# A change to a kernel

A Trainium2 kernel in raw Bass. Each change is traced through the code before it is run; then its result is given, and at the end why.

## The inputs

The reference program's inputs, by name, type and shape:

~~~text
x: float32 [1, 128, 256]
ctx_1024: float32 [1, 12544, 256]
mask_BxSxS2_bf0: bool [1, 128, 12544]
L0_xattn_Wq: float32 [256, 256]
L0_xattn_bq: float32 [256]
L0_xattn_Wk: float32 [256, 256]
L0_xattn_bk: float32 [256]
L0_xattn_Wv: float32 [256, 256]
L0_xattn_bv: float32 [256]
L0_attn_Wqvk: float32 [256, 768]
L0_attn_Wo: float32 [256, 256]
L0_ffn_w_gate: float32 [768, 256]
L0_ffn_w_up: float32 [768, 256]
L0_ffn_w_down: float32 [256, 768]
~~~

## The kernel

This version passes the check below. Parts that the changes do not touch are left out, as marked.

~~~python
import concourse.bass as bass
from concourse import mybir
from contextlib import ExitStack
H = 16
HD = 16
D = H * HD
Q = 128
SK = 12544
F = 768
P = 128
DC = D // P
KT = SK // P
T = 7
NB = KT // T
BK = T * P
HK = BK // 2
HT = H // DC
PR = H // 2
SLOTS = 3
STRIDE = SLOTS + 1
SR = 96
VW = HD + 1
TILE_ROWS = P // 4
PAIR_ROWS = P // 2
MAX_ROWS = (32, 96)
NG = H // 2
PIECES = 4
UP = (6, 8)
GROUPS = [range(g + w * UP[0], g + UP[0] + w * UP[1]) for g in range(0, T * PR, sum(UP)) for w in range(2)]
UNITS = len(GROUPS)
SLOTS_P = 4
V_TILES = [range(t, min(t + 2, T)) for t in range(0, T, 2)]
NV = len(V_TILES)
PROJECTIONS = (("k", 0, 0), None, ("v", 0), None, ("k", 0, 1), None, ("v", 1), None,
               ("k", 1, 0), None, ("v", 2), None, ("k", 1, 1), None, ("v", 3), None)
ROOT_GUESS = 1597463007.0
LEAST = -3.0e38
MAGIC = 12582912.0
EPS = 1e-5
BIG = -float(2 ** 60)
BLOCK = 32
FT = F // P
FH = F // 2
LAG = NG // 2
PREPARE_SLOT = 9
WARM_FIRST = 9
WARM_OPEN = 2
WARM_FOLD = 23
WARM_PASS = 5
WARM_SELF = (0, 0, 0, 1)
WARM = (14, 10, 8, 10, 14, 18, 6, 2)
def perceiver_layer(nc: bass.Bass, x_d, ctx_d, maskn_d, maskt_d, wqn_d, wqr_d, bqn_d, bqr_d, wk_d, bk_d, wv_d, bv_d,
                    wqvk_d, wo_d, wgate_d, wup_d, wdown_d, eye_d, headmask_d, pairmask_d, causal_d, out_d):
    f32, f32r, bf16 = mybir.dt.float32, mybir.dt.float32r, mybir.dt.bfloat16
    i32, u8 = mybir.dt.int32, mybir.dt.uint8
    ALU, ACT, AX = mybir.AluOpType, mybir.ActivationFunctionType, mybir.AxisListType
    k_hi_d = nc.dram_tensor("k_hi_scratch", [NB, DC, P, BK], f32, kind="Internal").ap()
    k_lo_d = nc.dram_tensor("k_lo_scratch", [NB, DC, P, BK], f32, kind="Internal").ap()
    v_d = nc.dram_tensor("v_scratch", [NB, P, T * H * VW], f32, kind="Internal").ap()
    with ExitStack() as stack_of_contexts:
        enter = stack_of_contexts.enter_context
        def sb(name, shape, dt=f32):
            return enter(nc.sbuf_tensor(name, shape, dt))
        def sem(name):
            return enter(nc.semaphore(name))
# ... lines 66 to 71 left out
        WN = 3 * DC * F
# ... lines 73 to 80 left out
        middle = sb("middle", [P, 4 * 8 * Q])
# ... lines 82 to 98 left out
        eye = sb("eye", [P, P])
# ... lines 100 to 111 left out
        x2 = sb("x2", [P, D])
        x3 = sb("x3", [P, D])
        xn = sb("xn", [P, D])
        xt = sb("xt", [P, DC, Q])
        block_max = sb("block_max", [P, H, 4])
        row_max, run_max = block_max[:, :, 2], block_max[:, :, 3]
        peak = sb("peak", [P, 2])
        stats = sb("stats", [P, 24])
        small = sb("small", [P, 16])
        parity_mask = sb("parity_mask", [P, 2])
        magic = sb("magic", [P, 3])
# ... lines 123 to 127 left out
        ps_a = enter(nc.psum_tensor("ps_a", [P, 7, 512], f32))
        ps_k = enter(nc.psum_tensor("ps_k", [P, 512], f32))
        ps_v = ps_a[:, 6, :]
        UNIT_BANK = (0, UP[0] // 2)
        attended = ps_k[:, :]
        ps_x = ps_a[:, 4, :]
        flipped_banks = (ps_a[:, 4, :], ps_a[:, 5, :], ps_v, ps_k[:, :])
        turn_banks = (ps_v, ps_a[:, 5, :], ps_k[:, :], ps_a[:, 0, :])
        wk_in, wv_in, w_high, eyes_set = sem("wk_in"), sem("wv_in"), sem("w_high"), sem("eyes_set")
        x_in, eye_in, wqn_in, bq_in, masks_in, rows_in = (
            sem(n) for n in ("x_in", "eye_in", "wqn_in", "bq_in", "masks_in", "rows_in"))
# ... lines 139 to 163 left out
        normed, transposed, transposed_copied = sem("normed"), sem("transposed"), sem("transposed_copied")
# ... lines 165 to 172 left out
        variance_ready, root_ready = sem("variance_ready"), sem("root_ready")
        wv_ready, wv_turned, wv_copied, wo_done = sem("wv_ready"), sem("wv_turned"), sem("wv_copied"), sem("wo_done")
        peak_ready, peak_spread = sem("peak_ready"), sem("peak_spread")
        ffn_projected, gate_ready, sig_ready = sem("ffn_projected"), sem("gate_ready"), sem("sig_ready")
        up_scale_ready, up_shifted, up_clipped, up_unshifted, both_scales_ready, up_scaled = (
            sem(n) for n in ("up_scale_ready", "up_shifted", "up_clipped", "up_unshifted", "both_scales_ready", "up_scaled"))
        o_ready, o_turned, o0_copied, o1_copied, down_done, result_ready = (
            sem(n) for n in ("o_ready", "o_turned", "o0_copied", "o1_copied", "down_done", "result_ready"))
        dve_steps = sem("dve_steps")
        s_probs_t = middle[:, H * Q:2 * H * Q].rearrange("p (j n q) -> p j n q", j=4, n=4)
        w_blocks = w_raw.rearrange("p (n b) -> p n b", b=BLOCK)
        ffn_wt = w_raw[:, DC * F:].rearrange("p (w c o) -> p w c o", w=2, c=DC)
        eye_4 = down_w[:, 0:STRIDE * P]
        down_wt = down_w[:, :].rearrange("p (t o) -> p t o", t=FT)
# ... lines 187 to 190 left out
        up_q, gate_q = late[:, 0:F], late[:, F:2 * F]
        sig = late[:, 2 * F:3 * F]
        qr = v_in[:, 0:PR * Q].rearrange("p (a q) -> p a q", a=PR)
        qh = v_in[:, PR * Q:2 * PR * Q].rearrange("p (a q) -> p a q", a=PR)
        hidden = late[:, 3 * F:4 * F]
        hidden_t = middle[:, 0:F].rearrange("p (t q) -> p t q", t=FT)
        def first_piece(tile, n):
            c, half = n % 2, slice(n // 2 * HK, (n // 2 + 1) * HK)
            return tile[:, c, half]
        def group_heads(u):
            m, e, n = u // 4, u // 2 % 2, u % 2
            rows = ((2, 3), (0, 1)) if n == 0 else ((0, 1), (2, 3))
            return [[(j, m * HT + 2 * j + e) for j in part] for part in rows]
        def copied_rows(u):
            return running[:, 2 * (u ^ 1):2 * (u ^ 1) + 2, :]
        def pair_scores(u, w):
            bank = w * (2 + 2 * (u % 2))
            return ps_a[:, bank:bank + 2, 0:HK]
        def cell(u, k, ab):
            if UP[u % 2] == 8:
                return 2 * ab + k // 4, k % 4
            if ab == 0:
                return (1, k) if k < 2 else (0, k - 2)
            return (2, k) if k < 4 else (1, k - 2)
        def max_rows(ab, part):
            row, a = MAX_ROWS[ab], part * PR // 2
            return (q_stack[row:row + 1, a:a + PR // 2, ab, :],
                    ps_a[row:row + 1, 3 + 2 * part:5 + 2 * part, :].rearrange("p n (a b q) -> p (n a) b q", a=2, b=2)[:, :, ab, :])
        def scored_in(slot):
            u = slot // 2
            return (1, u + LAG) if u < LAG else (0, u - LAG)
        block = enter(nc.Block())
        @block.sync
        def _(sp):
            sp.dma_start(x0[:], x_d).then_inc(x_in, 16)
            sp.dma_start(eye[:], eye_d).then_inc(eye_in, 16)
            sp.dma_start(w_kv[:, 0:DC * D], wk_d.rearrange("p c n -> p (c n)")).then_inc(wk_in, 16)
            for n in range(2):
                half = slice(n * HK, (n + 1) * HK)
                sp.dma_start(ctx_t.rearrange("p (c k) -> p c k", c=DC)[:, :, half], ctx_d[0][:, :, half]).then_inc(first_in[n], 16)
            sp.dma_start(w_kv[:, DC * D:], wv_d.rearrange("p c n -> p (c n)")).then_inc(wv_in, 16)
            sp.dma_start(wqn[:], wqn_d).then_inc(wqn_in, 16)
# ... lines 233 to 248 left out
            def load(s, par):
                sp.wait_ge(ctx_split, (s - 1) * PIECES)
                sp.dma_start(ctx_bufs[par], ctx_d[s]).then_inc(ctx_in[par], 16)
            def store_keys(s, par, m):
                sp.wait_ge(hi_ready, (s * DC + m + 1) * 2)
                sp.dma_start(k_hi_d[s, m], k_hi[:, par, m, :].bitcast(f32)).then_inc(hi_stored[par][m], 16)
                sp.wait_ge(lo_ready, (s * DC + m + 1) * 2)
                sp.dma_start(k_lo_d[s, m], k_lo[:, m, :].bitcast(f32)).then_inc(lo_stored[m], 16)
            def store_values(s, par):
                sp.wait_ge(v_evacuated, s * NV + NV)
                sp.dma_start(v_d[s], v_new[:, par].rearrange("p t h w -> p (t h w)")).then_inc(v_stored[par], 16)
# ... lines 260 to 266 left out
            def load_keys(b, par):
                for m in range(DC):
                    for slot in range(1, STRIDE):
                        src = (k_lo_d if slot == 2 else k_hi_d)[b, m]
                        sp.dma_start(k_stack[slot::STRIDE, par, m * PR // 2:(m + 1) * PR // 2, :].bitcast(f32),
                                     src.rearrange("(p r) k -> r p k", r=2 * HD)).then_inc(stack_in[par], 16)
            def load_values(b, par):
                sp.dma_start(v_in[:, par * T * H * VW:(par + 1) * T * H * VW], v_d[b]).then_inc(v_back[par], 16)
            def wait_keys_stored(b):
                for m in range(DC):
                    sp.wait_ge(hi_stored[b][m], 16)
                    sp.wait_ge(lo_stored[m], 16 * (b + 1))
# ... lines 279 to 322 left out
            def split_context(s, par, first):
                for n in range(PIECES):
                    pool.wait_ge(ctx_hi_ready, s * PIECES + n + 1)
                    if not first:
                        pool.wait_ge(run_taken, (s - 2) * NG + LAG + 2 * n)
                    c, half = n // 2, slice(n % 2 * HK, (n % 2 + 1) * HK)
                    nc.gpsimd.tensor_tensor(ctx_lo[:, par, c, half], ctx_bufs[par][:, c * BK:(c + 1) * BK][:, half],
                                            ctx_hi[:, par, c, half].bitcast(f32), ALU.subtract).then_inc(ctx_split, 1)
            def load_rows(s, par, first):
                if not first:
                    pool.wait_ge(mask_in[par], (s - par) * 8)
                    pool.wait_ge(max_scored, (s - 1) * NG)
                pool.dma_start(mask_b[:, par, :], maskn_d[s].bitcast(u8)).then_inc(mask_in[par], 16)
            def spread_queries(ab):
                nc.gpsimd.tensor_scalar(q_stack[:, :, ab, :], qr, row_mask[:, ab:ab + 1], 1.0, ALU.mult,
                                        ALU.mult).then_inc(q_spread, 1)
                nc.gpsimd.tensor_scalar(qh, qr, row_mask[:, 2 + ab:3 + ab], 1.0, ALU.mult, ALU.mult).then_inc(q_spread, 1)
                pool.wait_ge(q_spread, 4 * ab + 1)
                nc.gpsimd.tensor_scalar(q_stack[:, :, ab, :], q_stack[:, :, ab, :].bitcast(f32), row_mask[:, 4:5], 1.0,
                                        ALU.mult, ALU.mult).then_inc(q_spread, 1)
                pool.wait_ge(q_spread, 4 * ab + 3)
                nc.gpsimd.tensor_tensor(q_stack[:, :, ab, :], q_stack[:, :, ab, :].bitcast(f32), qh,
                                        ALU.add).then_inc(q_spread, 1)
                pool.wait_ge(q_spread, 4 * ab + 4)
# ... lines 347 to 381 left out
        def _(act):
            def high_piece(s, par, n):
                c, half = n // 2, slice(n % 2 * HK, (n % 2 + 1) * HK)
                act.wait_ge(ctx_in[par], s * 8 + par * 8)
                nc.scalar.copy(ctx_hi[:, par, c, half], ctx_bufs[par][:, c * BK:(c + 1) * BK][:, half]).then_inc(ctx_hi_ready, 1)
            def root(nth):
                act.wait_ge(variance_ready, nth)
                nc.scalar.activation(small[:, 2:3], stats[:, 9:10], ACT.Sqrt, bias=magic[:, 2:3]).then_inc(root_ready, 1)
            def high_weights(part, arrived):
                act.wait_ge(arrived, 16)
                nc.scalar.copy(w_hi[:, part].rearrange("p c n -> p (c n)"),
                               w_kv[:, part * DC * D:(part + 1) * DC * D]).then_inc(w_high, 1)
            act.wait_ge(consts_set, 6)
            nc.scalar.activation(stats[:, 20:21], magic[:, 0:1], ACT.Sqrt)
            act.wait_ge(eye_in, 16)
            nc.scalar.copy(eye_4.rearrange("p (n s) -> p n s", s=STRIDE),
                           eye[:, :].unsqueeze(2).to_broadcast([P, P, STRIDE])).then_inc(eye_spread, 1)
            root(1)
            high_weights(0, wk_in)
            for n in range(PIECES):
                act.wait_ge(first_in[n // 2], 16)
                nc.scalar.copy(first_piece(ctx_hi[:, 0], n), first_piece(ctx_bufs[0].rearrange("p (c k) -> p c k", c=DC), n)
# ... lines 404 to 406 left out
            def evacuate_keys(s, par, m, n, first):
                act.wait_ge(k_projected, (s * DC + m) * 2 + n + 1)
                if not first and n == 0:
                    act.wait_ge(hi_stored[par][m], (s - par) * 8)
                nc.scalar.activation(k_hi[:, par, m, n * HK:(n + 1) * HK], ps_k[:, 0:HK], ACT.Identity,
                                     bias=bk[:, m:m + 1]).then_inc(hi_ready, 1)
            def evacuate_values(s, par, k):
                act.wait_ge(v_projected, s * NV + k + 1)
                tiles = V_TILES[k]
                nc.scalar.copy(v_new[:, par, tiles[0]:tiles[-1] + 1, :, 0:HD],
                               ps_v[:, 0:len(tiles) * D].rearrange("p (t h d) -> p t h d", t=len(tiles), h=H)
                               ).then_inc(v_evacuated, 1)
            def copy_scores(s, u):
                act.wait_ge(max_scored, s * NG + u + 1)
                if isinstance(s, int) and s == 0:
                    nc.scalar.copy(copied_rows(u), pair_scores(u, 0)).then_inc(run_taken, 1)
                else:
                    act.wait_ge(run_taken, s * NG + u - 1)
                    nc.scalar.copy(staged[:, u % 2], pair_scores(u, 0)).then_inc(max_copied, 1)
            def evacuate(s, par, first=False, ahead=2):
                if not (isinstance(s, int) and s < 2):
                    act.wait_ge(max_scored, (s - 1) * NG)
                    act.wait_ge(v_stored[par], (s - par) * 8)
                for slot, work in enumerate(PROJECTIONS):
                    if first and slot == PREPARE_SLOT:
                        act.wait_ge(causal_in, 16)
                        nc.scalar.copy(causal_b[:], causal[:]).then_inc(eyes_set, 1)
                    if slot % 2:
                        continue
# ... lines 436 to 478 left out
            for part in range(2):
                act.wait_ge(max_rows_ready, 2 * part + 2)
                nc.scalar.mul(*max_rows(0, part), 1.0).then_inc(first_rows_set, 1)
            for par in range(2):
                act.wait_ge(v_stored[par], 16 * NB // 2)
            with act.Fori(0, NB // 2) as i:
                for u in range(2 * UNITS):
# ... lines 486 to 489 left out
                    nc.scalar.activation(probs[u % SLOTS_P][:, 0:width],
                                         ps_a[:, UNIT_BANK[u % 2]:UNIT_BANK[u % 2] + UP[u % 2] // 2, :].rearrange("p a n -> p (a n)"),
                                         ACT.Exp).then_inc(exp_done, 1)
            nc.scalar.activation(stats[:, 20:21], magic[:, 0:1], ACT.Sqrt)
            root(2)
            nc.scalar.activation(stats[:, 21:22], magic[:, 1:2], ACT.Exp)
            act.wait_ge(k2_projected, 1)
            nc.scalar.copy(k2_t.rearrange("p m k -> p (m k)"), ps_v[:, 0:D]).then_inc(k2_copied, 1)
            act.wait_ge(v2_projected, 1)
            nc.scalar.copy(v2_sb[:, :, 0:HD], ps_a[:, 5, 0:D].rearrange("p (h d) -> p h d", h=H)).then_inc(v2_copied, 1)
            for j in range(4):
                act.wait_ge(self_lowered, j + 1)
                nc.scalar.activation(s_probs_t[:, j].rearrange("p n q -> p (n q)"), flipped_banks[j], ACT.Exp,
                                     scale=1.0 / D ** 0.5).then_inc(self_exp, 1)
            nc.scalar.activation(stats[:, 22:23], magic[:, 0:1], ACT.Sqrt)
            root(3)
            nc.scalar.activation(stats[:, 23:24], magic[:, 0:1], ACT.Sigmoid)
            act.wait_ge(gate_ready, 1)
            nc.scalar.activation(sig, gate_q, ACT.Sigmoid, scale=65536.0).then_inc(sig_ready, 1)
            act.wait_ge(up_scale_ready, 1)
            nc.scalar.activation(up_q.rearrange("p (n f) -> p n f", n=2), ps_a[:, 0:2, 0:FH], ACT.Identity,
                                 bias=magic[:, 0:1], scale=small[:, 13:14]).then_inc(up_shifted, 1)
            act.wait_ge(up_clipped, 1)
            nc.scalar.activation(up_q, up_q, ACT.Identity, bias=magic[:, 1:2]).then_inc(up_unshifted, 1)
            act.wait_ge(up_unshifted, 1)
            act.wait_ge(both_scales_ready, 1)
            nc.scalar.activation(up_q, up_q, ACT.Copy, scale=small[:, 14:15]).then_inc(up_scaled, 1)
            act.wait_ge(o_turned, 1)
            nc.scalar.activation(hidden_t[:, 0:3, :].rearrange("p t q -> p (t q)"), turn_banks[0][:, 0:3 * Q],
                                 ACT.Identity, bias=magic[:, 1:2]).then_inc(o0_copied, 1)
            act.wait_ge(result_ready, 1)
            act.dma_start(out_d, x3[:]).then_inc(out_stored, 16)
        @block.vector
        def _(dve):
            steps = [0]
            def link(instruction):
                steps[0] += 1
                instruction.then_inc(dve_steps, 1)
                dve.wait_ge(dve_steps, steps[0])
            def layernorm_by_root(nth, src):
                link(nc.vector.bn_stats(stats[:, 0:6], src))
                nc.vector.bn_aggr(stats[:, 8:10], stats[:, 0:6]).then_inc(variance_ready, 1)
                dve.wait_ge(variance_ready, nth)
                nc.vector.tensor_scalar(small[:, 1:2], stats[:, 9:10], EPS, -0.5, ALU.add, ALU.mult)
                dve.wait_ge(root_ready, nth)
                link(nc.vector.reciprocal(small[:, 3:4], small[:, 2:3]))
                link(nc.vector.tensor_scalar(small[:, 6:7], small[:, 3:4], small[:, 3:4], small[:, 1:2], ALU.mult, ALU.mult))
                link(nc.vector.tensor_scalar(small[:, 5:6], small[:, 6:7], 1.5, small[:, 3:4], ALU.add, ALU.mult))
                return nc.vector.tensor_scalar(xn[:], src, stats[:, 8:9], small[:, 5:6], ALU.subtract, ALU.mult)
            def copy_turned(nth, psum):
                dve.wait_ge(transposed, nth)
                nc.vector.tensor_copy(xt[:, :, :].rearrange("p c q -> p (c q)"), psum).then_inc(transposed_copied, 1)
            nc.vector.memset(row_mask[:], 0.0).then_inc(row_mask_clear, 1)
            dve.wait_ge(x_in, 16)
            layernorm_by_root(1, x0[:]).then_inc(normed, 1)
            copy_turned(1, ps_a[:, 0, 0:D])
            def low_piece(n):
                dve.wait_ge(ctx_hi_ready, n + 1)
                nc.vector.tensor_tensor(first_piece(ctx_lo[:, 0], n), first_piece(ctx_bufs[0].rearrange("p (c k) -> p c k", c=DC), n),
                                        first_piece(ctx_hi[:, 0], n).bitcast(f32), ALU.subtract).then_inc(ctx_split, 1)
            def low_weights(part):
                dve.wait_ge(w_high, part + 1)
                nc.vector.tensor_tensor(w_lo[:, part].rearrange("p c n -> p (c n)"), w_kv[:, part * DC * D:(part + 1) * DC * D],
                                        w_hi[:, part].rearrange("p c n -> p (c n)").bitcast(f32),
                                        ALU.subtract).then_inc(w_split, 1)
            low_piece(0)
            low_piece(1)
# ... lines 557 to 559 left out
            def low_keys(s, par, m, n):
                half = slice(n * HK, (n + 1) * HK)
                dve.wait_ge(hi_ready, (s * DC + m) * 2 + n + 1)
                if n == 0 and not (isinstance(s, int) and s == 0):
                    dve.wait_ge(lo_stored[m], s * 16)
                nc.vector.scalar_tensor_tensor(k_lo[:, m, half], ps_k[:, 0:HK], bk[:, m:m + 1],
                                               k_hi[:, par, m, half].bitcast(f32), ALU.add,
                                               ALU.subtract).then_inc(lo_ready, 1)
# ... lines 568 to 577 left out
            def ask_flag(n):
                dve.wait_ge(mask_all_in[n], 16)
                nc.vector.tensor_reduce(flag_f[:, n:n + 1], mask_all[:, n * SK // 8:(n + 1) * SK // 8], AX.X,
                                        ALU.max).then_inc(flag_asked, 1)
# ... lines 582 to 590 left out
            def maximum(s, par, u):
                known = isinstance(s, int)
                dve.wait_ge(max_scored, s * NG + u + 1)
                nc.vector.tensor_reduce(block_max[:, 2 * u:2 * u + 2, par], pair_scores(u, 1), AX.X, ALU.max).then_inc(max_taken, 1)
                if not (known and s == 0):
                    if u % LAG == 0:
                        dve.wait_ge(run_taken, (s - 1) * NG + LAG + u)
                    dve.wait_ge(max_copied, (s - 1) * NG + u + 1)
                    nc.vector.tensor_tensor(copied_rows(u), copied_rows(u), staged[:, u % 2], ALU.max).then_inc(run_taken, 1)
            def fold_block_maxima(s, par):
                dve.wait_ge(max_taken, s * NG + NG)
                dve.wait_ge(row_max_ready, s + 1)
                nc.vector.tensor_tensor(row_max, row_max, block_max[:, :, par], ALU.max).then_inc(row_max_ready, 1)
            def step(s, par, slots=range(0, H, 2)):
                for slot in slots:
                    work = PROJECTIONS[slot]
                    if work[0] == "k":
                        low_keys(s, par, work[1], work[2])
                    of_last, u = scored_in(slot)
                    maximum(s - of_last, (1 - par) if of_last else par, u)
                    if u == NG - 1:
                        fold_block_maxima(s - 1, 1 - par)
# ... lines 613 to 663 left out
            nc.vector.tensor_tensor(q2_split.rearrange("p e m q -> p e (m q)"),
                                    ps_a[:, 4, 0:D].unsqueeze(1).to_broadcast([P, 2, D]),
                                    parity_mask[:, :].unsqueeze(2).to_broadcast([P, 2, D]), ALU.mult).then_inc(q2_copied, 1)
            for j in range(4):
                dve.wait_ge(self_scored, 1)
                nc.vector.tensor_reduce(self_max[:, 4 * j:4 * j + 4], ps_a[:, j, :].rearrange("p (n k) -> p n k", n=4),
                                        AX.X, ALU.max, negate=True).then_inc(self_max_ready, 1)
            for half in range(2):
                dve.wait_ge(self_attended, half + 1)
                nc.vector.tensor_copy(sums_sb[:, half * D:(half + 1) * D], ps_a[:, half, half * D:(half + 1) * D]
                                      ).then_inc(self_copied, 1)
# ... lines 675 to 683 left out
            dve.wait_ge(wv_turned, 1)
            nc.vector.tensor_copy(xt[:, :, :].rearrange("p c q -> p (c q)"), ps_k[:, 0:D]).then_inc(wv_copied, 1)
            dve.wait_ge(wo_done, 1)
            link(nc.vector.tensor_tensor(x2[:], ps_x[:, 0:D], x1[:], ALU.add))
            def ask_peak(views):
                for n, view in enumerate(views):
                    last = nc.vector.tensor_reduce(peak[:, n:n + 1], view, AX.X, ALU.max, apply_absolute_value=True)
                last.then_inc(peak_ready, 1)
            def scales(nth, count, at):
                dve.wait_ge(peak_spread, nth)
                link(nc.vector.tensor_reduce(small[:, at:at + 1], ps_x[:, 0:count * P], AX.X, ALU.max))
                link(nc.vector.tensor_scalar(small[:, at:at + 1], small[:, at:at + 1], 1.0 / 32767.0, 1e-12,
                                             ALU.mult, ALU.max))
                return nc.vector.reciprocal(small[:, at + 1:at + 2], small[:, at:at + 1])
            def round_up_to_magic(dst, src, at):
                link(nc.vector.tensor_scalar(dst, src, small[:, at + 1:at + 2], MAGIC, ALU.mult, ALU.add))
                return nc.vector.tensor_scalar(dst, dst, MAGIC + 32767.0, MAGIC - 32768.0, ALU.min, ALU.max)
            link(layernorm_by_root(3, x2[:]))
            ask_peak([xn[:]])
            link(scales(1, 1, 8))
            round_up_to_magic(xn[:], xn[:], 8).then_inc(normed, 1)
            dve.wait_ge(transposed, 3)
            nc.vector.tensor_scalar(xt[:, :, :].rearrange("p c q -> p (c q)"), ps_k[:, 0:D], MAGIC, small[:, 8:9],
                                    ALU.subtract, ALU.mult).then_inc(transposed_copied, 1)
            up_ps, gate_ps = ps_a[:, 0:2, 0:FH], ps_a[:, 2:4, 0:FH]
            for n in range(2):
                dve.wait_ge(ffn_projected, n + 1)
                last = nc.vector.tensor_reduce(peak[:, n:n + 1], gate_ps[:, n, :], AX.X, ALU.max, apply_absolute_value=True)
            last.then_inc(peak_ready, 1)
            link(scales(2, 2, 8))
            link(nc.vector.tensor_scalar(small[:, 10:11], small[:, 8:9], 1.0 / 65536.0, None, ALU.mult))
            link(round_up_to_magic(gate_q.rearrange("p (n f) -> p n f", n=2), gate_ps, 8))
            nc.vector.tensor_scalar(gate_q, gate_q, MAGIC, small[:, 10:11], ALU.subtract, ALU.mult).then_inc(gate_ready, 1)
            dve.wait_ge(ffn_projected, 4)
            ask_peak([up_ps[:, n, :] for n in range(2)])
            dve.wait_ge(sig_ready, 1)
            link(nc.vector.tensor_scalar(sig, sig, 65536.0, MAGIC, ALU.mult, ALU.add))
            scales(3, 2, 12).then_inc(up_scale_ready, 1)
            link(nc.vector.tensor_scalar(sig, sig, MAGIC + 65535.0, MAGIC, ALU.min, ALU.subtract))
            link(nc.vector.scalar_tensor_tensor(hidden, sig, 0.0, gate_q, ALU.max, ALU.mult))
            ask_peak([hidden])
            dve.wait_ge(up_shifted, 1)
            nc.vector.tensor_scalar(up_q, up_q, MAGIC + 32767.0, MAGIC - 32768.0, ALU.min, ALU.max).then_inc(up_clipped, 1)
            link(scales(4, 1, 8))
            nc.vector.tensor_scalar(small[:, 14:15], small[:, 8:9], small[:, 12:13], None, ALU.mult).then_inc(both_scales_ready, 1)
            link(round_up_to_magic(hidden, hidden, 8))
            dve.wait_ge(up_scaled, 1)
            link(nc.vector.scalar_tensor_tensor(hidden, hidden, MAGIC, up_q, ALU.subtract, ALU.mult))
            ask_peak([hidden])
            link(scales(5, 1, 8))
            for n in range(2):
                half = hidden[:, n * FH:(n + 1) * FH]
                round_up_to_magic(half, half, 8).then_inc(o_ready, 1)
            dve.wait_ge(o_turned, 2)
            nc.vector.tensor_scalar(hidden_t[:, 3:6, :].rearrange("p t q -> p (t q)"), turn_banks[1][:, 0:3 * Q],
                                    MAGIC, None, ALU.subtract).then_inc(o1_copied, 1)
            dve.wait_ge(down_done, 1)
            nc.vector.scalar_tensor_tensor(x3[:], ps_k[:, 0:D], small[:, 8:9], x2[:], ALU.mult, ALU.add).then_inc(result_ready, 1)
        @block.tensor
        def _(pe):
            part_pairs = ((w_hi, ctx_hi), (w_hi, ctx_lo), (w_lo, ctx_hi))
            terms = [(w, part, c) for w, part in part_pairs for c in range(DC)]
            def project_keys(s, par, m, n):
                very_first = isinstance(s, int) and s == 0 and m == 0 and n == 0
                if not very_first:
                    pe.wait_ge(lo_ready, (s * DC + m) * 2 + n)
                for k, (w, part, c) in enumerate(terms):
                    if very_first:
                        pe.wait_ge((ctx_hi_ready, ctx_split, w_split)[k // DC], c + 1 if k < 2 * DC else 1)
                    last = nc.tensor.matmul(ps_k[:, 0:HK], w[:, 0, c, m * P:(m + 1) * P],
                                            part[:, par, c, n * HK:(n + 1) * HK], start=(k == 0), stop=(k == len(terms) - 1))
                last.then_inc(k_projected, 1)
            def project_values(s, par, k):
                if not (isinstance(s, int) and s == 0 and k == 0):
                    pe.wait_ge(v_evacuated, s * NV + k)
                for n, t in enumerate(V_TILES[k]):
                    for j, (w, part, c) in enumerate(terms):
                        last = nc.tensor.matmul(ps_v[:, n * D:(n + 1) * D], part[:, par, c, t * P:(t + 1) * P],
                                                w[:, 1, c, :], start=(j == 0), stop=(j == len(terms) - 1))
                last.then_inc(v_projected, 1)
            def project(s, par, slot):
                work = PROJECTIONS[slot]
                if work is None:
                    return
                if work[0] == "k":
                    project_keys(s, par, *work[1:])
                else:
                    project_values(s, par, work[1])
# ... lines 772 to 799 left out
            def keep_clock(bank, count):
                for _ in range(count):
                    nc.tensor.matmul(bank, zeros_b[:, 0:P], zeros_b[:], start=True, stop=True)
# ... lines 803 to 841 left out
                def slots(s, par, which):
                    for slot in which:
                        project(s, par, slot)
                        of_last, u = scored_in(slot)
                        score_for_max(s - of_last, (1 - par) if of_last else par, u, masked)
                def step(s, par):
                    pe.wait_ge(ctx_split, (s + 1) * PIECES)
                    slots(s, par, range(0, H, 2))
# ... lines 850 to 895 left out
                def add_up(b_par, u, slot):
                    for k in range(2 * len(GROUPS[u])):
                        t, h = divmod(2 * GROUPS[u][0] + k, H)
                        j, c = h % 4, h // 4
                        bank, at = cell(u, k // 2, k % 2)
                        col = bank * 4 + at
                        last = nc.tensor.matmul(attended[32 * j:32 * j + VW, c * Q:(c + 1) * Q], v_ring[:, b_par, t, h, :],
                                                probs[slot][:, col * Q:(col + 1) * Q], start=False, stop=False,
                                                skip_group_check=True)
                    last.then_inc(prob_slots_free, 1)
                def arrive(b, par):
                    pe.wait_ge(stack_in[par], (b - par) * 48 + 96)
                    if masked:
                        pe.wait_ge(mask_t_in[par], (b - par) * 8 + 16)
# ... lines 910 to 936 left out
            def finish():
# ... lines 938 to 941 left out
                def turn_rows(nth):
                    pe.wait_ge(normed, nth)
                    for c in range(DC):
                        last = nc.tensor.transpose(ps_k[:, c * Q:(c + 1) * Q], xn[:, c * P:(c + 1) * P], eye[:])
                    last.then_inc(transposed, 1)
                    pe.wait_ge(transposed_copied, nth)
                for j in range(4):
                    nc.tensor.matmul(ps_a[:, j, :], big_eye[:], causal_b[:, :].unsqueeze(1).to_broadcast([P, 4, Q]),
                                     start=True, stop=False, skip_group_check=True)
                keep_clock(ps_v, WARM[0])
                turn_rows(2)
                pe.wait_ge(attn_w_in, 32)
                def project_rows(out, at):
                    for c in range(DC):
                        last = nc.tensor.matmul(out, wqvk[:, c, at:at + P], xt[:, c, :], start=(c == 0), stop=(c == DC - 1))
                    return last
# ... lines 958 to 966 left out
                def self_scores(banks, flipped):
                    for m in range(DC):
                        for e in range(2):
                            for j in range(4):
                                rows = slice(j * TILE_ROWS, (j + 1) * TILE_ROWS)
                                q, keys = q2_split[rows, e, m, :], k2_t[rows, m, :]
                                n = 2 * m + e
                                last = nc.tensor.matmul(banks[j][:, n * Q:(n + 1) * Q], keys if flipped else q, q if flipped else keys,
                                                        start=False, stop=not flipped, skip_group_check=True)
                    return last
                def causal_terms(js):
                    for j in js:
                        nc.tensor.matmul(flipped_banks[j], causal_b[:], big_eye[:].unsqueeze(1).to_broadcast([P, 4, Q]),
                                         start=True, stop=False, skip_group_check=True)
# ... lines 981 to 987 left out
                def lower(j):
                    pe.wait_ge(self_max_ready, j + 1)
                    for n in range(4):
                        at = 4 * j + n
                        last = nc.tensor.matmul(flipped_banks[j][:, n * Q:(n + 1) * Q], self_max[:, at:at + 1].to_broadcast([P, P]),
                                                eye_b[:], start=False, stop=True, skip_group_check=True)
                    last.then_inc(self_lowered, 1)
                def attend_self(j):
                    pe.wait_ge(self_exp, j + 1)
                    for n in range(4):
                        h = n // 2 * HT + 2 * j + n % 2
                        last = nc.tensor.matmul(ps_a[32 * n:32 * n + VW, j // 2, j * Q:(j + 1) * Q], v2_sb[:, h, :], s_probs_t[:, j, n, :],
                                                start=True, stop=True, skip_group_check=True)
                    return last
# ... lines 1002 to 1021 left out
                last.then_inc(wo_done, 1)
                def spread_peaks(nth, count):
                    pe.wait_ge(peak_ready, nth)
                    for n in range(count):
                        last = nc.tensor.matmul(ps_x[:, n * P:(n + 1) * P], peak[:, n:n + 1].to_broadcast([P, P]), eye[:],
                                                start=True, stop=True)
                    last.then_inc(peak_spread, 1)
                keep_clock(ps_v, WARM[1])
                spread_peaks(1, 1)
                keep_clock(ps_v, WARM[2])
                turn_rows(3)
                pe.wait_ge(weights_ready, 1)
                for w in (1, 0):
                    for n in range(2):
                        for c in range(DC):
                            last = nc.tensor.matmul(ps_a[:, 2 * w + n, 0:FH], xt[:, c, :], ffn_wt[:, w, c, n * FH:(n + 1) * FH],
                                                    start=(c == 0), stop=(c == DC - 1))
                            if (w, n, c) == (0, 0, 0):
                                spread_peaks(2, 2)
                        last.then_inc(ffn_projected, 1)
                keep_clock(ps_v, WARM[3])
                spread_peaks(3, 2)
                keep_clock(ps_v, WARM[4])
                spread_peaks(4, 1)
                keep_clock(ps_v, WARM[5])
                spread_peaks(5, 1)
                keep_clock(ps_v, WARM[6])
                for t in range(FT):
                    if t % 3 == 0:
                        pe.wait_ge(o_ready, t // 3 + 1)
                    last = nc.tensor.transpose(turn_banks[t // 3][:, (t % 3) * Q:(t % 3 + 1) * Q], hidden[:, t * P:(t + 1) * P], eye[:])
                    if t % 3 == 2:
                        last.then_inc(o_turned, 1)
                for t in range(FT):
                    if t % 3 == 0:
                        pe.wait_ge(o1_copied if t else o0_copied, 1)
                    last = nc.tensor.matmul(ps_k[:, 0:D], hidden_t[:, t, :], down_wt[:, t, :], start=(t == 0), stop=(t == FT - 1))
                last.then_inc(down_done, 1)
            for masked in (False, True):
                with pe.If(masked_flag == int(masked)):
                    attend(masked)
                    finish()
def kernel(x, ctx_1024, mask_BxSxS2_bf0, L0_xattn_Wq, L0_xattn_bq, L0_xattn_Wk, L0_xattn_bk, L0_xattn_Wv, L0_xattn_bv,
# ... lines 1065 to 1068 left out
    def chunks(w):
        return np.ascontiguousarray(np.asarray(w).reshape(-1, P, np.asarray(w).shape[1]).transpose(1, 0, 2))
    def squares(w):
        n_out, n_in = np.asarray(w).shape
        w = np.asarray(w).reshape(n_out // 32, 32, n_in // P, P // 32, 32)
        return w.transpose(3, 1, 2, 0, 4).reshape(P, n_in // P * n_out)
    def words(a):
        return np.ascontiguousarray(a).view(np.int32)
# ... lines 1077 to 1104 left out
    for name, a in arrays.items():
        a = np.ascontiguousarray(a)
        inputs[f"in_{name}"] = a
        args.append(nc.dram_tensor(f"in_{name}", a.shape, mybir.dt.from_np(a.dtype), kind="ExternalInput").ap())
    out = nc.dram_tensor("out", (Q, D), mybir.dt.float32, kind="ExternalOutput").ap()
# ... lines 1110 to 1113 left out
~~~

## The check

Each version is built for the chip and then run in the instruction-level simulator with its race detector on. The run must end, and the outputs must be finite and agree with the reference within bounds. A version can fail by a data race, a semaphore race, a deadlock, NaN or inf, wrong values, a read of memory that it has not written, or a refusal by the build. The simulator fills memory that was never written with NaN and refuses most reads of bytes that still belong to an earlier tile.

## Change 1, to the kernel above

~~~diff
--- before.py
+++ after.py
@@ -36,6 +36,7 @@
 ROOT_GUESS = 1597463007.0
 LEAST = -3.0e38
 MAGIC = 12582912.0
+TILE_PARTS = (slice(0, 1), slice(1, 3), slice(3, 6))
 EPS = 1e-5
 BIG = -float(2 ** 60)
 BLOCK = 32
@@ -48,7 +49,7 @@
 WARM_FOLD = 23
 WARM_PASS = 5
 WARM_SELF = (0, 0, 0, 1)
-WARM = (14, 10, 8, 10, 14, 18, 6, 2)
+WARM = (14, 10, 7, 8, 9, 13, 6, 2)
 def perceiver_layer(nc: bass.Bass, x_d, ctx_d, maskn_d, maskt_d, wqn_d, wqr_d, bqn_d, bqr_d, wk_d, bk_d, wv_d, bv_d,
                     wqvk_d, wo_d, wgate_d, wup_d, wdown_d, eye_d, headmask_d, pairmask_d, causal_d, out_d):
     f32, f32r, bf16 = mybir.dt.float32, mybir.dt.float32r, mybir.dt.bfloat16
@@ -132,7 +133,6 @@
         attended = ps_k[:, :]
         ps_x = ps_a[:, 4, :]
         flipped_banks = (ps_a[:, 4, :], ps_a[:, 5, :], ps_v, ps_k[:, :])
-        turn_banks = (ps_v, ps_a[:, 5, :], ps_k[:, :], ps_a[:, 0, :])
         wk_in, wv_in, w_high, eyes_set = sem("wk_in"), sem("wv_in"), sem("w_high"), sem("eyes_set")
         x_in, eye_in, wqn_in, bq_in, masks_in, rows_in = (
             sem(n) for n in ("x_in", "eye_in", "wqn_in", "bq_in", "masks_in", "rows_in"))
@@ -176,8 +176,10 @@
         ffn_projected, gate_ready, sig_ready = sem("ffn_projected"), sem("gate_ready"), sem("sig_ready")
         up_scale_ready, up_shifted, up_clipped, up_unshifted, both_scales_ready, up_scaled = (
             sem(n) for n in ("up_scale_ready", "up_shifted", "up_clipped", "up_unshifted", "both_scales_ready", "up_scaled"))
-        o_ready, o_turned, o0_copied, o1_copied, down_done, result_ready = (
-            sem(n) for n in ("o_ready", "o_turned", "o0_copied", "o1_copied", "down_done", "result_ready"))
+        rows_rounded, gate_scale_ready, gate_shifted = sem("rows_rounded"), sem("gate_scale_ready"), sem("gate_shifted")
+        last_scale_ready, part_shifted, part_ready, down_done, result_ready = (
+            sem(n) for n in ("last_scale_ready", "part_shifted", "part_ready", "down_done", "result_ready"))
+        gate_size_ready, signs_taken, signs_ready = sem("gate_size_ready"), sem("signs_taken"), sem("signs_ready")
         dve_steps = sem("dve_steps")
         s_probs_t = middle[:, H * Q:2 * H * Q].rearrange("p (j n q) -> p j n q", j=4, n=4)
         w_blocks = w_raw.rearrange("p (n b) -> p n b", b=BLOCK)
@@ -193,7 +195,8 @@
         qr = v_in[:, 0:PR * Q].rearrange("p (a q) -> p a q", a=PR)
         qh = v_in[:, PR * Q:2 * PR * Q].rearrange("p (a q) -> p a q", a=PR)
         hidden = late[:, 3 * F:4 * F]
-        hidden_t = middle[:, 0:F].rearrange("p (t q) -> p t q", t=FT)
+        gate_size = middle[:, 0:F]
+        gate_sign, up_sign = (middle[:, F + n * FH:F + (n + 1) * FH].bitcast(bf16) for n in range(2))
         def first_piece(tile, n):
             c, half = n % 2, slice(n // 2 * HK, (n // 2 + 1) * HK)
             return tile[:, c, half]
@@ -397,6 +400,7 @@
             nc.scalar.copy(eye_4.rearrange("p (n s) -> p n s", s=STRIDE),
                            eye[:, :].unsqueeze(2).to_broadcast([P, P, STRIDE])).then_inc(eye_spread, 1)
             root(1)
+            nc.scalar.activation(stats[:, 21:22], magic[:, 1:2], ACT.Exp)
             high_weights(0, wk_in)
             for n in range(PIECES):
                 act.wait_ge(first_in[n // 2], 16)
@@ -504,8 +508,15 @@
             nc.scalar.activation(stats[:, 22:23], magic[:, 0:1], ACT.Sqrt)
             root(3)
             nc.scalar.activation(stats[:, 23:24], magic[:, 0:1], ACT.Sigmoid)
+            act.wait_ge(transposed, 3)
+            nc.scalar.copy(xt[:, :, :].rearrange("p c q -> p (c q)"), ps_k[:, 0:D]).then_inc(transposed_copied, 1)
+            act.wait_ge(gate_scale_ready, 1)
+            nc.scalar.activation(gate_q[:, FH:F], ps_a[:, 3, 0:FH], ACT.Identity, bias=magic[:, 0:1],
+                                 scale=small[:, 9:10]).then_inc(gate_shifted, 1)
             act.wait_ge(gate_ready, 1)
-            nc.scalar.activation(sig, gate_q, ACT.Sigmoid, scale=65536.0).then_inc(sig_ready, 1)
+            nc.scalar.activation(sig, gate_q, ACT.Sigmoid).then_inc(sig_ready, 1)
+            nc.scalar.activation(gate_size, gate_q, ACT.Abs).then_inc(gate_size_ready, 1)
+            nc.scalar.activation(gate_sign, gate_q, ACT.Sign).then_inc(signs_taken, 1)
             act.wait_ge(up_scale_ready, 1)
             nc.scalar.activation(up_q.rearrange("p (n f) -> p n f", n=2), ps_a[:, 0:2, 0:FH], ACT.Identity,
                                  bias=magic[:, 0:1], scale=small[:, 13:14]).then_inc(up_shifted, 1)
@@ -513,10 +524,13 @@
             nc.scalar.activation(up_q, up_q, ACT.Identity, bias=magic[:, 1:2]).then_inc(up_unshifted, 1)
             act.wait_ge(up_unshifted, 1)
             act.wait_ge(both_scales_ready, 1)
-            nc.scalar.activation(up_q, up_q, ACT.Copy, scale=small[:, 14:15]).then_inc(up_scaled, 1)
-            act.wait_ge(o_turned, 1)
-            nc.scalar.activation(hidden_t[:, 0:3, :].rearrange("p t q -> p (t q)"), turn_banks[0][:, 0:3 * Q],
-                                 ACT.Identity, bias=magic[:, 1:2]).then_inc(o0_copied, 1)
+            nc.scalar.activation(up_q, up_q, ACT.Abs, scale=small[:, 14:15]).then_inc(up_scaled, 1)
+            nc.scalar.activation(up_sign.rearrange("p (n f) -> p n f", n=2), ps_a[:, 0:2, 0:FH], ACT.Sign).then_inc(signs_taken, 1)
+            act.wait_ge(last_scale_ready, 1)
+            for part in TILE_PARTS[1:]:
+                columns = hidden[:, part.start * Q:part.stop * Q]
+                nc.scalar.activation(columns, columns, ACT.Identity, bias=magic[:, 0:1],
+                                     scale=small[:, 9:10]).then_inc(part_shifted, 1)
             act.wait_ge(result_ready, 1)
             act.dma_start(out_d, x3[:]).then_inc(out_stored, 16)
         @block.vector
@@ -695,48 +709,61 @@
                 link(nc.vector.tensor_scalar(small[:, at:at + 1], small[:, at:at + 1], 1.0 / 32767.0, 1e-12,
                                              ALU.mult, ALU.max))
                 return nc.vector.reciprocal(small[:, at + 1:at + 2], small[:, at:at + 1])
-            def round_up_to_magic(dst, src, at):
-                link(nc.vector.tensor_scalar(dst, src, small[:, at + 1:at + 2], MAGIC, ALU.mult, ALU.add))
+            def shift_up(dst, src, at):
+                return nc.vector.tensor_scalar(dst, src, small[:, at + 1:at + 2], MAGIC, ALU.mult, ALU.add)
+            def limit(dst):
                 return nc.vector.tensor_scalar(dst, dst, MAGIC + 32767.0, MAGIC - 32768.0, ALU.min, ALU.max)
-            link(layernorm_by_root(3, x2[:]))
+            layernorm_by_root(3, x2[:]).then_inc(normed, 1)
+            dve.wait_ge(normed, 3)
             ask_peak([xn[:]])
             link(scales(1, 1, 8))
-            round_up_to_magic(xn[:], xn[:], 8).then_inc(normed, 1)
-            dve.wait_ge(transposed, 3)
-            nc.vector.tensor_scalar(xt[:, :, :].rearrange("p c q -> p (c q)"), ps_k[:, 0:D], MAGIC, small[:, 8:9],
-                                    ALU.subtract, ALU.mult).then_inc(transposed_copied, 1)
+            dve.wait_ge(transposed_copied, 3)
+            turned_rows = xt[:, :, :].rearrange("p c q -> p (c q)")
+            link(shift_up(turned_rows, turned_rows, 8))
+            link(limit(turned_rows))
+            nc.vector.tensor_scalar(turned_rows, turned_rows, MAGIC, small[:, 8:9], ALU.subtract, ALU.mult).then_inc(rows_rounded, 1)
             up_ps, gate_ps = ps_a[:, 0:2, 0:FH], ps_a[:, 2:4, 0:FH]
             for n in range(2):
                 dve.wait_ge(ffn_projected, n + 1)
                 last = nc.vector.tensor_reduce(peak[:, n:n + 1], gate_ps[:, n, :], AX.X, ALU.max, apply_absolute_value=True)
             last.then_inc(peak_ready, 1)
-            link(scales(2, 2, 8))
-            link(nc.vector.tensor_scalar(small[:, 10:11], small[:, 8:9], 1.0 / 65536.0, None, ALU.mult))
-            link(round_up_to_magic(gate_q.rearrange("p (n f) -> p n f", n=2), gate_ps, 8))
-            nc.vector.tensor_scalar(gate_q, gate_q, MAGIC, small[:, 10:11], ALU.subtract, ALU.mult).then_inc(gate_ready, 1)
+            scales(2, 2, 8).then_inc(gate_scale_ready, 1)
+            dve.wait_ge(gate_scale_ready, 1)
+            link(shift_up(gate_q[:, 0:FH], gate_ps[:, 0, :], 8))
+            dve.wait_ge(gate_shifted, 1)
+            link(limit(gate_q))
+            nc.vector.tensor_scalar(gate_q, gate_q, MAGIC, small[:, 8:9], ALU.subtract, ALU.mult).then_inc(gate_ready, 1)
             dve.wait_ge(ffn_projected, 4)
             ask_peak([up_ps[:, n, :] for n in range(2)])
             dve.wait_ge(sig_ready, 1)
-            link(nc.vector.tensor_scalar(sig, sig, 65536.0, MAGIC, ALU.mult, ALU.add))
+            link(nc.vector.tensor_scalar(sig, sig, 65535.0 / 65536.0, MAGIC / 65536.0, ALU.min, ALU.add))
+            link(nc.vector.tensor_scalar(sig, sig, MAGIC / 65536.0, None, ALU.subtract))
             scales(3, 2, 12).then_inc(up_scale_ready, 1)
-            link(nc.vector.tensor_scalar(sig, sig, MAGIC + 65535.0, MAGIC, ALU.min, ALU.subtract))
-            link(nc.vector.scalar_tensor_tensor(hidden, sig, 0.0, gate_q, ALU.max, ALU.mult))
-            ask_peak([hidden])
+            dve.wait_ge(gate_size_ready, 1)
+            nc.vector.tensor_tensor_reduce(hidden, sig, gate_size, 1.0, 0.0, ALU.mult, ALU.max, peak[:, 0:1]).then_inc(peak_ready, 1)
             dve.wait_ge(up_shifted, 1)
-            nc.vector.tensor_scalar(up_q, up_q, MAGIC + 32767.0, MAGIC - 32768.0, ALU.min, ALU.max).then_inc(up_clipped, 1)
+            limit(up_q).then_inc(up_clipped, 1)
             link(scales(4, 1, 8))
             nc.vector.tensor_scalar(small[:, 14:15], small[:, 8:9], small[:, 12:13], None, ALU.mult).then_inc(both_scales_ready, 1)
-            link(round_up_to_magic(hidden, hidden, 8))
+            link(shift_up(hidden, hidden, 8))
+            link(nc.vector.tensor_scalar(hidden, hidden, MAGIC + 32767.0, MAGIC, ALU.min, ALU.subtract))
             dve.wait_ge(up_scaled, 1)
-            link(nc.vector.scalar_tensor_tensor(hidden, hidden, MAGIC, up_q, ALU.subtract, ALU.mult))
-            ask_peak([hidden])
-            link(scales(5, 1, 8))
-            for n in range(2):
-                half = hidden[:, n * FH:(n + 1) * FH]
-                round_up_to_magic(half, half, 8).then_inc(o_ready, 1)
-            dve.wait_ge(o_turned, 2)
-            nc.vector.tensor_scalar(hidden_t[:, 3:6, :].rearrange("p t q -> p (t q)"), turn_banks[1][:, 0:3 * Q],
-                                    MAGIC, None, ALU.subtract).then_inc(o1_copied, 1)
+            nc.vector.tensor_tensor_reduce(hidden, hidden, up_q, 1.0, 0.0, ALU.mult, ALU.max, peak[:, 0:1]).then_inc(peak_ready, 1)
+            dve.wait_ge(signs_taken, 2)
+            nc.vector.tensor_tensor(gate_sign, gate_sign, up_sign, ALU.mult).then_inc(signs_ready, 1)
+            scales(5, 1, 8).then_inc(last_scale_ready, 1)
+            dve.wait_ge(last_scale_ready, 1)
+            for n, part in enumerate(TILE_PARTS):
+                at = slice(part.start * Q, part.stop * Q)
+                columns = hidden[:, at]
+                if n == 0:
+                    link(shift_up(columns, columns, 8))
+                else:
+                    dve.wait_ge(part_shifted, n)
+                if n == 0:
+                    dve.wait_ge(signs_ready, 1)
+                link(nc.vector.tensor_scalar(columns, columns, MAGIC + 32767.0, MAGIC, ALU.min, ALU.subtract))
+                nc.vector.tensor_tensor(columns, columns, gate_sign[:, at], ALU.mult).then_inc(part_ready, 1)
             dve.wait_ge(down_done, 1)
             nc.vector.scalar_tensor_tensor(x3[:], ps_k[:, 0:D], small[:, 8:9], x2[:], ALU.mult, ALU.add).then_inc(result_ready, 1)
         @block.tensor
@@ -944,12 +971,12 @@
                     for c in range(DC):
                         last = nc.tensor.transpose(ps_k[:, c * Q:(c + 1) * Q], xn[:, c * P:(c + 1) * P], eye[:])
                     last.then_inc(transposed, 1)
-                    pe.wait_ge(transposed_copied, nth)
                 for j in range(4):
                     nc.tensor.matmul(ps_a[:, j, :], big_eye[:], causal_b[:, :].unsqueeze(1).to_broadcast([P, 4, Q]),
                                      start=True, stop=False, skip_group_check=True)
                 keep_clock(ps_v, WARM[0])
                 turn_rows(2)
+                pe.wait_ge(transposed_copied, 2)
                 pe.wait_ge(attn_w_in, 32)
                 def project_rows(out, at):
                     for c in range(DC):
@@ -1027,18 +1054,21 @@
                                                 start=True, stop=True)
                     last.then_inc(peak_spread, 1)
                 keep_clock(ps_v, WARM[1])
+                turn_rows(3)
                 spread_peaks(1, 1)
                 keep_clock(ps_v, WARM[2])
-                turn_rows(3)
                 pe.wait_ge(weights_ready, 1)
+                pe.wait_ge(rows_rounded, 1)
                 for w in (1, 0):
-                    for n in range(2):
+                    for t in range(FT):
                         for c in range(DC):
-                            last = nc.tensor.matmul(ps_a[:, 2 * w + n, 0:FH], xt[:, c, :], ffn_wt[:, w, c, n * FH:(n + 1) * FH],
+                            last = nc.tensor.matmul(ps_a[:, 2 * w + t // 3, (t % 3) * Q:(t % 3 + 1) * Q],
+                                                    ffn_wt[:, w, c, t * P:(t + 1) * P], xt[:, c, :],
                                                     start=(c == 0), stop=(c == DC - 1))
-                            if (w, n, c) == (0, 0, 0):
+                            if (w, t, c) == (0, 1, 0):
                                 spread_peaks(2, 2)
-                        last.then_inc(ffn_projected, 1)
+                        if t % 3 == 2:
+                            last.then_inc(ffn_projected, 1)
                 keep_clock(ps_v, WARM[3])
                 spread_peaks(3, 2)
                 keep_clock(ps_v, WARM[4])
@@ -1046,16 +1076,10 @@
                 keep_clock(ps_v, WARM[5])
                 spread_peaks(5, 1)
                 keep_clock(ps_v, WARM[6])
-                for t in range(FT):
-                    if t % 3 == 0:
-                        pe.wait_ge(o_ready, t // 3 + 1)
-                    last = nc.tensor.transpose(turn_banks[t // 3][:, (t % 3) * Q:(t % 3 + 1) * Q], hidden[:, t * P:(t + 1) * P], eye[:])
-                    if t % 3 == 2:
-                        last.then_inc(o_turned, 1)
-                for t in range(FT):
-                    if t % 3 == 0:
-                        pe.wait_ge(o1_copied if t else o0_copied, 1)
-                    last = nc.tensor.matmul(ps_k[:, 0:D], hidden_t[:, t, :], down_wt[:, t, :], start=(t == 0), stop=(t == FT - 1))
+                for n, part in enumerate(TILE_PARTS):
+                    pe.wait_ge(part_ready, n + 1)
+                    for t in range(part.start, part.stop):
+                        last = nc.tensor.matmul(ps_k[:, 0:D], hidden[:, t * Q:(t + 1) * Q], down_wt[:, t, :], start=(t == 0), stop=(t == FT - 1))
                 last.then_inc(down_done, 1)
             for masked in (False, True):
                 with pe.If(masked_flag == int(masked)):
~~~

### Trace

1. Hunks in order.
- `TILE_PARTS` = tiles 0:1, 1:3, 3:6. `WARM` entries 2 to 5 shrink.
- `turn_banks` is dropped. The `o_*` semaphores go (four names) and nine come, a net of five.
- `hidden_t` is replaced by `gate_size` (`middle` 0:768), `gate_sign` (768:1152 as bf16) and `up_sign` (1152:1536 as bf16).
- ACT: an early Exp, the copy `ps_k` to `xt`, half the gate shift, Abs and Sign ops, Abs on `up_q`, and in-place shifts of `hidden` parts.
- DVE: rounding moves after the transpose; the gate is rounded in halves; two `tensor_tensor_reduce`; the sign product; a loop over three parts.
- PE: `turn_rows` loses its wait; FFN operands swap; the hidden transposes vanish; down reads `hidden`.

2. Early Exp. It writes `stats[:, 21:22]` after `act.wait_ge(consts_set, 6)`, and no other printed access touches that column until the later Exp on the same engine. The lines setting `magic` are left out; column 2 is already read this early in `root(1)`. If column 1 holds -MAGIC, as its uses show, the exponential is 0. It is used nowhere else.

3. Does dropping the wait in `turn_rows` expose `xt` or `ps_k`? For nth = 2, `pe.wait_ge(transposed_copied, 2)` now follows the call. For nth = 3, PE next writes `ps_x` (bank 4), then waits `rows_rounded` 1 before reading `xt`. That increment follows DVE's `dve.wait_ge(transposed_copied, 3)`, so ACT's read of `ps_k` is finished long before the down matmul rewrites it. Closed by `rows_rounded`.

4. `transposed_copied` now has a third increment from ACT. It follows `transposed` 3, which PE issues after having met `transposed_copied` 2. The wait for 3 cannot be met by other increments. Likewise `xt`'s old readers (output projection) precede `wo_done`, then `x2`, then `normed` 3.

5. Norm and peak. `layernorm_by_root(3, x2[:]).then_inc(normed, 1)` then `dve.wait_ge(normed, 3)` before `ask_peak([xn[:]])`: the same-engine read after write that the Trainium skill's VectorE page warns of is covered. PE does `turn_rows(3)` and then needs `peak_ready` 1, already on its way from DVE; no cycle. The three operations on `turned_rows` are linked, the last one signalled. `small` 8 and 9 are settled by `link(scales(1, 1, 8))`. The scale is the same on every partition, because `spread_peaks` puts all 128 peaks on each row, so scaling after the transpose gives the same values.

6. FFN matmuls. For w = 1, t = 0: stationary `ffn_wt[:, 1, c, 0:128]`, moving `xt[:, c, :]`, output bank 2 columns 0:128 as [feature, query]. t = 2 raises `ffn_projected` to 1 (bank 2 full), t = 5 to 2 (bank 3), then w = 0 gives 3 and 4. DVE waits 1, 2 and 4. Does a later start in the bank spoil an earlier tile? The PSUM page says the start clears bits, not data, and each pair c = 0, 1 ends before the next start in that bank. The interruption after (0, 1, 0) is `spread_peaks(2, 2)`, which writes bank 4, so bank 0's bits stay. Good.

7. Could `spread_peaks(2, 2)` hang? It waits `peak_ready` 2, produced by DVE after `ffn_projected` 2, which PE has already raised. No.

8. Gate shift. ACT waits `gate_scale_ready`, reads bank 3 and writes `gate_q[:, 384:768]`; DVE reads bank 2 and writes 0:384. PE is in banks 0, 1 and 6. Different banks, so no collision. `limit(gate_q)` follows a link and `dve.wait_ge(gate_shifted, 1)`. `small` 9 is next rewritten by `scales(4, 1, 8)`, after that wait.

9. Sigmoid numbers. MAGIC / 65536 = 192, whose fp32 spacing is 2^-16, so adding and subtracting 192 rounds to 1/65536 as the old pair did, with the cap 65535/65536 first. The old maximum with zero is gone: a tiny negative sigmoid value would round to zero or at worst one step, which is small. The gate scale now carries no 65536 factor, and the sigmoid takes it without the scale; consistent.

10. `tensor_tensor_reduce(hidden, sig, gate_size, 1.0, 0.0, ALU.mult, ALU.max, peak[:, 0:1])`. All operands are SBUF fp32 starting at partition 0, so the quadrant rule is met. `sig` is linked, `gate_size` is waited through `gate_size_ready`. Both factors are magnitudes, so a maximum from 0 is the absolute peak. The builder's argument order is not shown; the arguments read as scale, initial scalar, two ops and the accumulator. `peak` was read by spread 3, and DVE met `peak_spread` 3 before this write.

11. Peak counts: xn 1, gate 2, up 3, first product 4, second 5. PE spreads 1 to 5 in that order. The unlinked write of `hidden` is followed by `scales(4, 1, 8)`, whose `peak_spread` 4 depends on `peak_ready` 4, so `shift_up(hidden, ...)` reads finished data. The second product is closed in the same way by `peak_spread` 5.

12. Up side. `up_q` is clipped, unshifted, then Abs with scale `small[:, 14:15]`, after `up_unshifted` and `both_scales_ready`; the scale is positive, so this is the magnitude. `up_sign` reads banks 0 and 1 raw. Does raw sign differ from rounded sign? Only where the rounded value is 0, and there the magnitude is 0. Nothing writes banks 0 or 1 afterwards, the old transposes having gone to `turn_banks`; `keep_clock` stays in `ps_v`.

13. Signs. `signs_taken` reaches 1 after the gate and 2 after up, both from ACT; DVE waits 2 and multiplies in bf16, exact for -1, 0, 1. `gate_sign` spans 768 bf16, so `gate_sign[:, at]` with 384:768 for the last part is in range. The later read waits `signs_ready`.

14. Is `middle` 768:1536 free? `s_probs_t` takes 2048:4096, so there is no overlap with it. Other aliases of the low half are in lines left out; no printed late reader uses it.

15. Final parts. DVE meets `last_scale_ready`, shifts columns 0:128, and ACT shifts 128:384 and 384:768, giving `part_shifted` 1 and 2. DVE n = 1 waits 1, n = 2 waits 2. The min and subtract is linked, then the sign product raises `part_ready` to 1, 2, 3. Middle trip: t = 1, 2 read `hidden[:, 128:384]` after `part_ready` 2. PE contracts feature rows: `hidden[:, t*Q:(t+1)*Q]` is [feature, query] and `down_wt[:, t, :]` is [feature, output], giving [query, output] as before. Scale `small` 8 from scales 5 stays for `x3`.

16. Waits lost with the old blocks: `o_ready`, `o_turned`, `o0_copied`, `o1_copied` guarded the removed transposes and their copies, and the down matmul's reads of those copies. The new `part_ready` covers the down matmul. ACT order: shift, sigmoid, sizes, signs, up, `last_scale_ready`; each DVE producer precedes DVE's dependence on the next ACT step, so no cycle appears.

17. Weighing. No printed line gives a fault. The riskiest new access is PE's direct read of `hidden`, rewritten by two engines; it is closed by `pe.wait_ge(part_ready, n + 1)` behind `dve.wait_ge(part_shifted, n)`. The remaining doubt is the unseen aliases of `middle` and the form of `tensor_tensor_reduce`. The forecast is that the version passes.

Verdict before the run: it passes the check (chance of passing: 80 in 100).

### Result

The version passed the check. It also gave the right result on a Trainium2 chip.

## Why change 1 passed

A near version failed with a data race:

~~~text
RaceCondition: Single-core race (core 0)
READ(stats) without proper synchronization with prior op WRITE(stats) which is DVE instruction #356, but this READ is only synchronized with DVE instructions through #355.
Prior Instruction I-1519 : DVE BNStatsAggregate wait:S[dve_steps]>=32 out=[dt.float32@stats_set+8:[[24, 128], [1, 2]]] in=[dt.float32@stats_set:[[24, 128], [1, 6]]]  update:S[variance_ready]++1
[cut]
~~~

From that version to this one:

~~~diff
--- before.py
+++ after.py
@@ -714,5 +714,5 @@
             def limit(dst):
                 return nc.vector.tensor_scalar(dst, dst, MAGIC + 32767.0, MAGIC - 32768.0, ALU.min, ALU.max)
-            layernorm_by_root(2, x2[:]).then_inc(normed, 1)
+            layernorm_by_root(3, x2[:]).then_inc(normed, 1)
             dve.wait_ge(normed, 3)
             ask_peak([xn[:]])
~~~

The place where the near version breaks is the third layer norm. Change 1 rewrites its call as `layernorm_by_root(3, x2[:]).then_inc(normed, 1)`. Inside the function, `bn_aggr(stats[:, 8:10], ...)` raises `variance_ready`, and only `dve.wait_ge(variance_ready, nth)` stands between that write and the next DVE instruction, which reads `stats[:, 9:10]`. The argument must therefore equal the number of increments up to and including this call's own. This is the third call, so 3 holds until this call's own `bn_aggr` is complete.

The near version passed 2. `variance_ready` had already reached 2 in the earlier norms, so the wait was met at once. The message shows the result: the prior operation is a `DVE BNStatsAggregate` writing `[24, 128], [1, 2]` at `stats_set+8` with `update:S[variance_ready]++1`, and a READ of `stats` is synchronized only through DVE #355, one short of #356. The reading instruction is cut off; the likely one is the `tensor_scalar` on `stats[:, 9:10]`. `root_ready` would also be waited at 2.

The rule comes from the message and the VectorE page: program order on DVE does not make a read after write safe without a semaphore. In the kernel before change 1 the call `link(layernorm_by_root(3, x2[:]))` had the same count.

The trace in hindsight. The outcome was right. Step 5 decided it only partly: it checked `normed` 3 but never counted `variance_ready` or `root_ready` against the argument 3, which the near version shows to be the fragile place.



Steps 2 and 14 leaned on left-out lines (`magic`, aliases of `middle`), step 10 on the guessed argument order of `tensor_tensor_reduce`. The simulator pass settles these for the simulator; the chip run also gave the right result.

To carry over. When a call that takes an occurrence number is rewritten, recount the increments of each semaphore waited with it, because a number one too low is met by an earlier occurrence and leaves a same-engine read after write on DVE unguarded.
